# A change to a kernel

A Trainium2 kernel in Tile for eight cores. Each change is traced through the code before it is run; then its result is given, and at the end why.

## The inputs

From the reference program:

~~~python
kernel_name = 'mk_perceiver_d1_seqx_r8_e53472'
~~~

The reference program's inputs, by name, type and shape, before any split over the cores:

~~~text
x: bfloat16 [32, 64, 128]
ctx_1024: bfloat16 [32, 1601, 128]
L0_xattn_Wq: bfloat16 [128, 128]
L0_xattn_bq: bfloat16 [128]
L0_xattn_Wk: bfloat16 [128, 128]
L0_xattn_bk: bfloat16 [128]
L0_xattn_Wv: bfloat16 [128, 128]
L0_xattn_bv: bfloat16 [128]
L0_xattn_Wo: bfloat16 [128, 128]
L0_attn_w_qkv: bfloat16 [128, 384]
L0_attn_b_qkv: bfloat16 [384]
L0_attn_a_q: bfloat16 [8, 16]
L0_attn_b_q: bfloat16 [16, 8]
L0_attn_a_v: bfloat16 [8, 16]
L0_attn_b_v: bfloat16 [16, 8]
L0_attn_w_proj: bfloat16 [128, 128]
L0_attn_b_proj: bfloat16 [128]
L0_ffn_gate_w: bfloat16 [8, 128]
L0_ffn_w1: bfloat16 [8, 512, 128]
L0_ffn_w2: bfloat16 [8, 128, 512]
L0_ffn_w3: bfloat16 [8, 512, 128]
~~~

## The kernel

This version passes the check below.

~~~python
import concourse.bass as bass
from concourse import mybir
from concourse.kernels.custom_comms.mesh import tile_mesh_allgather_device
F32 = mybir.dt.float32
BF = mybir.dt.bfloat16
AF = mybir.ActivationFunctionType
ALU = mybir.AluOpType
AX = mybir.AxisListType
B, N, E, H, M = 4, 64, 128, 16, 1601
SCALE = 8 ** -0.5
SHIFT = -60.0
KAPQ, KAPK = 6.5, 8.0
SHARD = ("core_a", "core_b", "hbm")
def input_shard_spec():
    return {"x": (SHARD, None, None), "ctx_1024": (SHARD, None, None)}
def bc(ap, axis, n):
    return ap.unsqueeze(axis).broadcast_to([*ap.shape[:axis], n, *ap.shape[axis:]])
class K:
    def __init__(self, tc, ins, outs):
        self.tc, self.nc, self.ins, self.outs = tc, tc.nc, ins, outs
        self.uid = 0
    def sb(self, shape, dt, name, tag=None, bufs=None):
        kw = {}
        if bufs:
            kw["bufs"] = bufs
        return self.pool.tile(shape, dt, name=name, tag=tag or name, **kw)
    def pm(self, shape, dt=F32):
        return self.psm.tile(shape, dt, name="pm", tag="pm")
    def load(self):
        nc, ins = self.nc, self.ins
        q2 = nc.scalar
        self.xin = self.sb([128, 2, E], BF, "xin")
        q2.dma_start(out=self.xin[:], in_=ins["x"].rearrange("(g b) n d -> (b n) g d", b=2))
        self.wnat = self.sb([128, 4, E], BF, "wnat")
        for i, k in enumerate(("Wk", "Wq", "Wv", "Wo")):
            q2.dma_start(out=self.wnat[:, i, :], in_=ins["L0_xattn_" + k][:, :])
        self.ctxT = [self.sb([128, M], BF, f"ctxT{b}") for b in range(B)]
        for b in range(B):
            for lo, hi in ((0, 512), (512, 1600)) if b == 0 else ((0, 1600),):
                nc.sync.dma_start_transpose(out=self.ctxT[b][:, lo:hi], in_=ins["ctx_1024"][b][lo:hi, :])
        self.ctxL = self.sb([128, B], BF, "ctxL")
        with nc.allow_non_contiguous_dma("last key columns"):
            nc.gpsimd.dma_start(out=self.ctxL[:], in_=ins["ctx_1024"][:, 1600, :].rearrange("b d -> d b"))
            self.bias = self.sb([128, 8], BF, "bias")
            for i, ap in enumerate((ins["L0_xattn_bq"][:], ins["L0_xattn_bv"][:], ins["L0_attn_b_qkv"][0:128], ins["L0_attn_b_qkv"][256:384])):
                nc.gpsimd.dma_start(out=self.bias[:, i : i + 1], in_=ap.rearrange("(p o) -> p o", o=1))
        self.wqkv = self.sb([128, 384], BF, "wqkv")
        nc.gpsimd.dma_start(out=self.wqkv[:], in_=ins["L0_attn_w_qkv"][:, :])
        self.wproj = self.sb([128, E], BF, "wproj")
        nc.gpsimd.dma_start(out=self.wproj[:], in_=ins["L0_attn_w_proj"][:, :])
        self.bproj = self.sb([1, E], BF, "bproj")
        nc.gpsimd.dma_start(out=self.bproj[:], in_=ins["L0_attn_b_proj"].rearrange("(o d) -> o d", o=1))
        self.lora = {}
        for k in ("q", "v"):
            a = self.sb([8, 16], BF, "la" + k)
            b_ = self.sb([16, 8], BF, "lb" + k)
            nc.gpsimd.dma_start(out=a[:], in_=ins["L0_attn_a_" + k][:, :])
            nc.gpsimd.dma_start(out=b_[:], in_=ins["L0_attn_b_" + k][:, :])
            self.lora[k] = (a, b_)
        self.gate = self.sb([8, E], BF, "gate")
        nc.gpsimd.dma_start(out=self.gate[:], in_=ins["L0_ffn_gate_w"][:, :])
        self.w1T = self.sb([128, 4096], BF, "w1T")
        self.w3T = self.sb([128, 4096], BF, "w3T")
        self.w2T = self.sb([128, 4, 1024], BF, "w2T")
        nc.sync.dma_start_transpose(out=self.w1T[:], in_=ins["L0_ffn_w1"].rearrange("e h d -> (e h) d"))
        nc.sync.dma_start_transpose(out=self.w3T[:], in_=ins["L0_ffn_w3"].rearrange("e h d -> (e h) d"))
        nc.sync.dma_start_transpose(out=self.w2T[:], in_=ins["L0_ffn_w2"].rearrange("e d h -> (e d) h"))
    def consts(self):
        nc = self.nc
        g = nc.gpsimd
        self.ident = self.sb([128, 128], BF, "ident")
        g.memset(self.ident[:], 0.0)
        g.affine_select(out=self.ident[:], in_=self.ident[:], pattern=[[-1, 128]], base=0, channel_multiplier=1, compare_op=ALU.not_equal, fill=1.0)
        m16 = self.sb([128, 16], BF, "m16")
        g.memset(m16[:], 1.0)
        g.affine_select(out=m16[:], in_=m16[:], pattern=[[-8, 16]], base=0, channel_multiplier=1, compare_op=ALU.is_ge, fill=0.0)
        g.affine_select(out=m16[:], in_=m16[:], pattern=[[8, 16]], base=7, channel_multiplier=-1, compare_op=ALU.is_ge, fill=0.0)
        self.mask8 = self.sb([128, 8], BF, "mask8")
        nc.vector.tensor_add(self.mask8[:], m16[:, 0:8], m16[:, 8:16])
        self.par = self.sb([128, 2], F32, "par")
        nc.vector.tensor_reduce(out=self.par[:], in_=m16[:].rearrange("p (a b) -> p b a", b=2), axis=AX.X, op=ALU.add)
        self.m16 = m16
        self.half = self.sb([128, 1], F32, "half")
        g.memset(self.half[:], -0.5)
        self.ones = self.sb([1, 128], BF, "ones")
        g.memset(self.ones[:], 1.0)
        self.shift = self.sb([128, 1], F32, "shift")
        g.memset(self.shift[:], SHIFT)
        self.vaug = [self.sb([128, 13, 8, 17], BF, f"vaug{b}") for b in range(B)]
        for b in range(B):
            g.memset(self.vaug[b][:, :, :, 16:17], 1.0)
        self.v2aug = [self.sb([128, 8, 17], BF, f"v2aug{b}") for b in range(2)]
        for b in range(2):
            g.memset(self.v2aug[b][:, :, 16:17], 1.0)
    def prep1(self):
        nc = self.nc
        self.wT = self.sb([128, 4, E], BF, "wT")
        for lo, hi in ((0, 2), (2, 4)):
            ps = self.pm([128, 2, E], BF)
            for i in range(lo, hi):
                nc.tensor.transpose(ps[:, i - lo, :], self.wnat[:, i, :], self.ident[:])
            nc.vector.tensor_copy(self.wT[:, lo:hi, :], ps[:])
        for b in range(B):
            nc.vector.tensor_copy(self.ctxT[b][:, 1600:1601], self.ctxL[:, b : b + 1])
        self.biasf = self.sb([128, 4], F32, "biasf")
        nc.vector.tensor_copy(self.biasf[:], self.bias[:, 0:4])
    def prep2(self):
        nc = self.nc
        self.wo2 = self.sb([128, 2, E], BF, "wo2")
        self.wp2 = self.sb([128, 2, E], BF, "wp2")
        for hh in range(2):
            nc.vector.tensor_scalar(out=self.wo2[:, hh, :], in0=self.wT[:, 3, :], scalar1=self.par[:, hh : hh + 1], scalar2=None, op0=ALU.mult)
            nc.vector.tensor_scalar(out=self.wp2[:, hh, :], in0=self.wproj[:], scalar1=self.par[:, hh : hh + 1], scalar2=None, op0=ALU.mult)
        i8 = self.ident[0:8, 0:8]
        r8 = self.sb([8, 16, 8], BF, "r8")
        nc.vector.tensor_copy(r8[:], bc(i8, 1, 16))
        self.wqv = self.sb([128, 2, E], BF, "wqv")
        self.bqv = self.sb([128, 2], BF, "bqv")
        self.bqf = self.sb([128, 2], F32, "bqf")
        bdm = []
        for i, k in enumerate(("q", "v")):
            a, b_ = self.lora[k]
            ps = self.pm([16, 128])
            nc.tensor.matmul(ps[:], a[:], r8[:].rearrange("p a b -> p (a b)"), start=True, stop=True)
            aT = self.sb([16, 128], BF, "aT" + k)
            nc.vector.tensor_scalar(out=aT[:], in0=ps[:], scalar1=2.0, scalar2=None, op0=ALU.mult)
            bt = self.sb([16, 16, 8], BF, "bt" + k)
            nc.vector.tensor_copy(bt[:], bc(b_[:], 1, 16))
            ps2 = self.pm([128, 128])
            nc.tensor.matmul(ps2[:], aT[:], bt[:].rearrange("p a b -> p (a b)"), start=True, stop=True)
            m = self.sb([128, 16, 8], F32, "bdf" + k)
            nc.vector.tensor_tensor(out=m[:], in0=ps2[:].rearrange("p (a b) -> p a b", b=8), in1=bc(self.m16[:], 2, 8), op=ALU.mult)
            mb = self.sb([128, 128], BF, "bdm" + k)
            nc.vector.tensor_add(mb[:], m[:].rearrange("p a b -> p (a b)"), self.ident[:])
            bdm.append(mb)
            wsl = self.wqkv[:, 0:128] if k == "q" else self.wqkv[:, 256:384]
            ps3 = self.pm([128, 128], BF)
            nc.tensor.transpose(ps3[:], wsl, self.ident[:])
            wt = self.sb([128, 128], BF, "wt" + k)
            nc.vector.tensor_copy(wt[:], ps3[:])
            ps4 = self.pm([128, 130])
            nc.tensor.matmul(ps4[:, 0:128], wt[:], mb[:], start=True, stop=True)
            nc.tensor.matmul(ps4[:, 128:129], mb[:], self.bias[:, 2 + i : 3 + i], start=True, stop=True)
            nc.vector.tensor_copy(self.wqv[:, i, :], ps4[:, 0:128])
            nc.vector.tensor_copy(self.bqv[:, i : i + 1], ps4[:, 128:129])
            nc.vector.tensor_copy(self.bqf[:, i : i + 1], ps4[:, 128:129])
        ps = self.pm([128, 2, E])
        nc.tensor.matmul(ps[:, 0, :], self.bias[:, 1:2].broadcast_to([128, 128]), self.wT[:, 3, :], start=True, stop=True)
        nc.tensor.matmul(ps[:, 1, :], self.bqv[:, 1:2].broadcast_to([128, 128]), self.wproj[:], start=True, stop=False)
        nc.tensor.matmul(ps[:, 1, :], self.ones[:], self.bproj[:], start=False, stop=True)
        self.crow = self.sb([128, 2, E], F32, "crow")
        nc.vector.tensor_copy(self.crow[:], ps[:])
        self.xc = self.sb([128, 2, E], F32, "xc")
        nc.gpsimd.tensor_tensor(self.xc[:], self.xin[:], bc(self.crow[:, 0, :], 1, 2), ALU.add)
        ps = self.pm([128, 8], BF)
        nc.tensor.transpose(ps[:], self.gate[:], self.ident[0:8, 0:8])
        self.gateT = self.sb([128, 8], BF, "gateT")
        nc.vector.tensor_copy(self.gateT[:], ps[:])
    def layernorm(self, x, tag):
        nc = self.nc
        st = self.sb([128, 6], F32, "st" + tag, bufs=2)
        mv = self.sb([128, 2], F32, "mv" + tag, bufs=2)
        nc.vector.bn_stats(st[:], x)
        nc.vector.bn_aggr(mv[:], st[:])
        ve = self.sb([128, 1], F32, "ve" + tag, bufs=2)
        nc.vector.tensor_scalar(out=ve[:], in0=mv[:, 1:2], scalar1=1e-5, scalar2=None, op0=ALU.add)
        rs = self.sb([128, 1], F32, "rs" + tag, bufs=2)
        nc.gpsimd.tensor_tensor(rs[:], ve[:], self.half[:], ALU.pow)
        xn = self.sb([128, E], BF, "xn" + tag, bufs=2)
        nc.vector.tensor_scalar(out=xn[:], in0=x, scalar1=mv[:, 0:1], scalar2=rs[:, 0:1], op0=ALU.subtract, op1=ALU.mult)
        return xn
    def transpose(self, x, tag):
        nc = self.nc
        ps = self.pm([128, 128], BF)
        nc.tensor.transpose(ps[:], x[:], self.ident[:])
        t = self.sb([128, 128], BF, "tp" + tag, bufs=2)
        nc.vector.tensor_copy(t[:], ps[:])
        return t
    def make_bd(self, qps, bias, tag):
        nc = self.nc
        qc = self.sb([128, 128], BF, "qc" + tag, bufs=2)
        nc.vector.tensor_scalar(out=qc[:], in0=qps, scalar1=bias, scalar2=KAPQ, op0=ALU.add, op1=ALU.min)
        out = []
        for bp in range(2):
            bd = self.sb([128, 8, 64], BF, f"bd{tag}{bp}", bufs=2)
            nc.vector.scalar_tensor_tensor(out=bd[:], in0=bc(qc[:, bp * 64 : bp * 64 + 64], 1, 8), scalar=-KAPQ, in1=bc(self.mask8[:], 2, 64), op0=ALU.max, op1=ALU.mult)
            out.append(bd)
        return out
    def q_pair(self, g):
        nc = self.nc
        xn = self.layernorm(self.xin[:, g, :], "a")
        xnT = self.transpose(xn, "a")
        ps = self.pm([128, 128])
        nc.tensor.matmul(ps[:], self.wT[:, 1, :], xnT[:], start=True, stop=True)
        return self.make_bd(ps[:], self.biasf[:, 0:1], "a")
    def kv(self, b):
        nc = self.nc
        kt = self.sb([128, M], BF, f"kt{b}")
        self.kt[b] = kt
        for c0 in range(0, 13, 4):
            lo, hi = c0 * 128, min(M, c0 * 128 + 512)
            ps = self.pm([128, 512])
            nc.tensor.matmul(ps[:, : hi - lo], self.wT[:, 0, :], self.ctxT[b][:, lo:hi], start=True, stop=True)
            nc.vector.tensor_scalar(out=kt[:, lo:hi], in0=ps[:, : hi - lo], scalar1=KAPK, scalar2=-KAPK, op0=ALU.min, op1=ALU.max)
            ps = self.pm([128, 4, 8, 16])
            nch = min(4, 13 - c0)
            for j in range(nch):
                k0, k1 = (c0 + j) * 128, min(M, (c0 + j) * 128 + 128)
                nc.tensor.matmul(ps[: k1 - k0, j].rearrange("p a b -> p (a b)"), self.ctxT[b][:, k0:k1], self.wT[:, 2, :], start=True, stop=True)
            kp = 128 if nch == 4 else 65
            nc.vector.tensor_copy(self.vaug[b][:kp, c0 : c0 + nch, :, 0:16], ps[:kp, :nch])
            yield
    def cross(self, b, bd):
        nc = self.nc
        kt, va = self.kt[b], self.vaug[b]
        bdf = bd[:].rearrange("p a n -> p (a n)")
        po = self.pso.tile([128, 8, 17], F32, name="po", tag="po")
        def av(c, kp, p):
            for hp in range(8):
                nc.tensor.matmul(po[:, hp, :], p[:kp, hp * 128 : hp * 128 + 128], va[:kp, c, hp, :], start=(c == 0 and hp == 0), stop=(c == 12 and hp == 7), skip_group_check=True)
        prev = None
        for c in range(13):
            k0, k1 = c * 128, min(M, c * 128 + 128)
            kp = k1 - k0
            s = self.pss.tile([128, 1024], F32, name="s", tag="s")
            for i in range(2):
                nc.tensor.matmul(s[:kp, i * 512 : i * 512 + 512], kt[64 * i : 64 * i + 64, k0:k1], bdf[64 * i : 64 * i + 64, :], start=True, stop=True)
            p = self.sb([128, 1024], BF, "p", bufs=6)
            nc.scalar.activation(p[:kp, :], s[:kp, :], AF.Exp, scale=SCALE, bias=self.shift[:kp, 0:1])
            if prev:
                av(*prev)
            prev = (c, kp, p)
            yield
        av(*prev)
        self.po[b] = po
    def normalise(self, po, tag):
        nc = self.nc
        rd = self.sb([128, 8], F32, "rd" + tag, bufs=2)
        nc.vector.reciprocal(rd[:], po[:, :, 16])
        on = self.sb([128, 8, 16], BF, "on" + tag, bufs=2)
        nc.vector.tensor_tensor(out=on[:], in0=po[:, :, 0:16], in1=bc(rd[:], 2, 16), op=ALU.mult)
        ps = self.pm([128, 128], BF)
        nc.tensor.transpose(ps[:], on[:].rearrange("p a b -> p (a b)"), self.ident[:])
        t = self.sb([128, 128], BF, "ot" + tag, bufs=2)
        nc.vector.tensor_copy(t[:], ps[:])
        return t
    def project(self, ots, w2):
        nc = self.nc
        ps = self.pm([128, 128])
        for bp in range(2):
            for hh in range(2):
                nc.tensor.matmul(ps[64 * bp : 64 * bp + 64, :], ots[bp][:, hh * 64 : hh * 64 + 64], w2[:, hh, :], start=(hh == 0), stop=(hh == 1))
        return ps
    def tail(self, g):
        nc = self.nc
        ps = self.project([self.ots[2 * g], self.ots[2 * g + 1]], self.wo2)
        x1 = self.sb([128, E], F32, "x1", bufs=2)
        nc.vector.tensor_add(x1[:], ps[:], self.xc[:, g, :])
        xn = self.layernorm(x1[:], "b")
        x1c = self.sb([128, E], F32, "x1c", bufs=2)
        nc.gpsimd.tensor_tensor(x1c[:], x1[:], self.crow[:, 1, :], ALU.add)
        xnT = self.transpose(xn, "b")
        ps = self.pm([128, 3, 128])
        nc.tensor.matmul(ps[:, 0, :], self.wqv[:, 0, :], xnT[:], start=True, stop=True)
        nc.tensor.matmul(ps[:, 1, :], self.wqkv[:, 128:256], xnT[:], start=True, stop=True)
        nc.tensor.matmul(ps[:, 2, :], xnT[:], self.wqv[:, 1, :], start=True, stop=True)
        bd = self.make_bd(ps[:, 0, :], self.bqf[:, 0:1], "b")
        kc = self.sb([128, 128], BF, "kc", bufs=2)
        nc.vector.tensor_scalar(out=kc[:], in0=ps[:, 1, :], scalar1=KAPK, scalar2=-KAPK, op0=ALU.min, op1=ALU.max)
        va = self.v2aug[g]
        nc.vector.tensor_copy(va[:, :, 0:16], ps[:, 2, :].rearrange("p (a b) -> p a b", b=16))
        yield
        s = self.pss.tile([128, 1024], F32, name="s", tag="s")
        for bp in range(2):
            for i in range(2):
                nc.tensor.matmul(s[64 * bp : 64 * bp + 64, i * 512 : i * 512 + 512], kc[64 * i : 64 * i + 64, bp * 64 : bp * 64 + 64], bd[bp][64 * i : 64 * i + 64].rearrange("p a n -> p (a n)"), start=True, stop=True)
        p = self.sb([128, 1024], BF, "p", bufs=6)
        nc.scalar.activation(p[:], s[:], AF.Exp, scale=SCALE, bias=self.shift[:, 0:1])
        ots = []
        for bp in range(2):
            po = self.pm([128, 8, 17])
            for hp in range(8):
                nc.tensor.matmul(po[:, hp, :], p[64 * bp : 64 * bp + 64, hp * 128 : hp * 128 + 128], va[64 * bp : 64 * bp + 64, hp, :], start=(hp == 0), stop=(hp == 7), skip_group_check=True)
            ots.append(self.normalise(po, "b"))
        yield
        ps = self.project(ots, self.wp2)
        x2 = self.sb([128, E], F32, "x2", bufs=2)
        nc.vector.tensor_add(x2[:], ps[:], x1c[:])
        xn2 = self.layernorm(x2[:], "c")
        xT = self.transpose(xn2, "c")
        ps = self.pm([128, 8])
        nc.tensor.matmul(ps[:], xT[:], self.gateT[:], start=True, stop=True)
        sc = self.sb([128, 8], F32, "sc", bufs=2)
        nc.vector.tensor_copy(sc[:], ps[:])
        top = self.sb([128, 8], F32, "top", bufs=2)
        nc.vector.max(top[:], sc[:])
        nm1 = self.sb([128, 1], F32, "nm1", bufs=2)
        nc.vector.tensor_scalar(out=nm1[:], in0=top[:, 0:1], scalar1=-1.0, scalar2=None, op0=ALU.mult)
        ex = self.sb([128, 8], F32, "ex", bufs=2)
        nc.scalar.activation(ex[:], sc[:], AF.Exp, bias=nm1[:, 0:1])
        em = self.sb([128, 8], F32, "em", bufs=2)
        nc.vector.scalar_tensor_tensor(out=em[:], in0=sc[:], scalar=top[:, 1:2], in1=ex[:], op0=ALU.is_ge, op1=ALU.mult)
        sm = self.sb([128, 1], F32, "sm", bufs=2)
        nc.vector.reduce_sum(out=sm[:], in_=em[:], axis=AX.X)
        rs = self.sb([128, 1], F32, "rsm", bufs=2)
        nc.vector.reciprocal(rs[:], sm[:])
        cw = self.sb([128, 8], F32, "cw", bufs=2)
        nc.vector.tensor_scalar(out=cw[:], in0=em[:], scalar1=rs[:, 0:1], scalar2=0.5, op0=ALU.mult, op1=ALU.mult)
        yield
        acc = x2
        for e in range(8):
            s = self.pss.tile([128, 1024], F32, name="s", tag="s")
            for w, off in ((self.w1T, 0), (self.w3T, 512)):
                for c in range(4):
                    nc.tensor.matmul(s[:, off + c * 128 : off + c * 128 + 128], w[:, e * 512 + c * 128 : e * 512 + c * 128 + 128], xT[:], start=True, stop=True)
            th = self.sb([128, 512], BF, "th", bufs=2)
            nc.scalar.activation(th[:], s[:, 0:512], AF.Tanh, scale=0.5)
            u = self.sb([128, 512], BF, "u", bufs=2)
            nc.vector.scalar_tensor_tensor(out=u[:], in0=th[:], scalar=1.0, in1=s[:, 0:512], op0=ALU.add, op1=ALU.mult)
            h = self.sb([128, 512], BF, "h", bufs=2)
            nc.vector.tensor_tensor(out=h[:], in0=u[:], in1=s[:, 512:1024], op=ALU.mult)
            py = self.pm([128, 128])
            for c in range(4):
                nc.tensor.matmul(py[:], h[:, c * 128 : c * 128 + 128], self.w2T[:, c, e * 128 : e * 128 + 128], start=(c == 0), stop=(c == 3))
            if e < 7:
                nacc = self.sb([128, E], F32, "acc", bufs=2)
            else:
                nacc = None
            nc.vector.scalar_tensor_tensor(out=(self.res[:, g, :] if e == 7 else nacc[:]), in0=py[:], scalar=cw[:, e : e + 1], in1=acc[:], op0=ALU.mult, op1=ALU.add)
            acc = nacc
            yield
    def run(self):
        tc, nc = self.tc, self.nc
        with tc.sbuf_pool(name="sb", bufs=1) as self.pool, tc.psum_pool(name="pss", bufs=2) as self.pss, tc.psum_pool(name="pso", bufs=1) as self.pso, tc.psum_pool(name="psm", bufs=3) as self.psm:
            self.res = self.sb([128, 2, E], BF, "res")
            self.every = self.sb([128, 8, 2, E], BF, "every")
            self.kt, self.po, self.ots = {}, {}, {}
            self.load()
            self.consts()
            self.prep1()
            bds = {0: self.q_pair(0)}
            kvs = [self.kv(b) for b in range(B)]
            next(kvs[0])
            tails = []
            for b in range(B):
                g = b // 2
                if g not in bds:
                    bds[g] = self.q_pair(g)
                for c, _ in enumerate(self.cross(b, bds[g][b % 2])):
                    if c % 4 == 0:
                        if c < 12:
                            next(kvs[b], None)
                        elif b + 1 < B:
                            next(kvs[b + 1], None)
                    if b == 0 and c == 4:
                        self.prep2()
                    for t in tails:
                        next(t, None)
                self.ots[b] = self.normalise(self.po[b], "x")
                if b % 2 == 1:
                    tails.append(self.tail(g))
            for t in tails:
                for _ in t:
                    pass
            tile_mesh_allgather_device(tc, self.every[:], self.res[:], "R p g f -> S p R g f", replica_groups=[list(range(8))])
            for g in range(2):
                nc.sync.dma_start(out=self.outs[0].rearrange("(r g b) n d -> (b n) g r d", g=2, b=2)[:, g], in_=self.every[:, :, g, :])
def kernel(tc, ins, outs):
    K(tc, ins, outs).run()
~~~

## The check

Each version is built for the chip and then run in the instruction-level simulator with its race detector on. The run must end, and the outputs must be finite and agree with the reference within bounds. A version can fail by a data race, a semaphore race, a deadlock, NaN or inf, wrong values, a read of memory that it has not written, or a refusal by the build. The simulator fills memory that was never written with NaN and refuses most reads of bytes that still belong to an earlier tile. Tile gives a tile its slot at its first write; tiles of one tag take their slots in the order in which the code first writes them, while other ready work may be reordered; a deadlock over slots is found when the kernel is built.

## Change 1, to the kernel above

~~~diff
--- before.py
+++ after.py
@@ -24,50 +24,63 @@
         if bufs:
             kw["bufs"] = bufs
         return self.pool.tile(shape, dt, name=name, tag=tag or name, **kw)
+    def pkv(self, shape, dt=F32):
+        return self.psk.tile(shape, dt, name="pk", tag="pk")
     def pm(self, shape, dt=F32):
         return self.psm.tile(shape, dt, name="pm", tag="pm")
     def load(self):
         nc, ins = self.nc, self.ins
-        q2 = nc.scalar
+        nc.scalar.preload_act_table_set("exp_and_others")
+        self.ctxT = [self.sb([128, M], BF, f"ctxT{b}") for b in range(B)]
         self.xin = self.sb([128, 2, E], BF, "xin")
-        q2.dma_start(out=self.xin[:], in_=ins["x"].rearrange("(g b) n d -> (b n) g d", b=2))
         self.wnat = self.sb([128, 4, E], BF, "wnat")
-        for i, k in enumerate(("Wk", "Wq", "Wv", "Wo")):
-            q2.dma_start(out=self.wnat[:, i, :], in_=ins["L0_xattn_" + k][:, :])
-        self.ctxT = [self.sb([128, M], BF, f"ctxT{b}") for b in range(B)]
-        for b in range(B):
-            for lo, hi in ((0, 512), (512, 1600)) if b == 0 else ((0, 1600),):
-                nc.sync.dma_start_transpose(out=self.ctxT[b][:, lo:hi], in_=ins["ctx_1024"][b][lo:hi, :])
-        self.ctxL = self.sb([128, B], BF, "ctxL")
-        with nc.allow_non_contiguous_dma("last key columns"):
-            nc.gpsimd.dma_start(out=self.ctxL[:], in_=ins["ctx_1024"][:, 1600, :].rearrange("b d -> d b"))
-            self.bias = self.sb([128, 8], BF, "bias")
-            for i, ap in enumerate((ins["L0_xattn_bq"][:], ins["L0_xattn_bv"][:], ins["L0_attn_b_qkv"][0:128], ins["L0_attn_b_qkv"][256:384])):
-                nc.gpsimd.dma_start(out=self.bias[:, i : i + 1], in_=ap.rearrange("(p o) -> p o", o=1))
+        self.rows = self.sb([16, E], BF, "rows")
         self.wqkv = self.sb([128, 384], BF, "wqkv")
-        nc.gpsimd.dma_start(out=self.wqkv[:], in_=ins["L0_attn_w_qkv"][:, :])
         self.wproj = self.sb([128, E], BF, "wproj")
-        nc.gpsimd.dma_start(out=self.wproj[:], in_=ins["L0_attn_w_proj"][:, :])
         self.bproj = self.sb([1, E], BF, "bproj")
-        nc.gpsimd.dma_start(out=self.bproj[:], in_=ins["L0_attn_b_proj"].rearrange("(o d) -> o d", o=1))
+        self.w1T = self.sb([128, 4096], BF, "w1T")
+        self.w3T = self.sb([128, 4096], BF, "w3T")
+        self.w2T = self.sb([128, 4, 1024], BF, "w2T")
+        def ctx(b, lo, hi):
+            nc.sync.dma_start_transpose(out=self.ctxT[b][:, lo:hi], in_=ins["ctx_1024"][b][lo:hi, :])
+        def wl(q, i, k):
+            q.dma_start(out=self.wnat[:, i, :], in_=ins["L0_xattn_" + k][:, :])
+        nc.scalar.dma_start(out=self.xin[:], in_=ins["x"].rearrange("(g b) n d -> (b n) g d", b=2))
+        ctx(0, 0, 512)
+        wl(nc.scalar, 0, "Wk")
+        wl(nc.scalar, 1, "Wq")
+        wl(nc.scalar, 2, "Wv")
+        ctx(0, 512, 1600)
+        g = nc.gpsimd
+        self.consts0()
+        g.dma_start(out=self.rows[0:4, :], in_=ins["ctx_1024"][:, 1600, :])
+        row = lambda n, lo, hi, at: g.dma_start(out=self.rows[at : at + (hi - lo) // 128, :], in_=ins[n][lo:hi].rearrange("(o d) -> o d", d=128))
+        row("L0_xattn_bq", 0, 128, 4)
+        self.consts1()
+        row("L0_xattn_bv", 0, 128, 5)
+        row("L0_attn_b_qkv", 0, 128, 6)
+        row("L0_attn_b_qkv", 256, 384, 7)
+        g.dma_start(out=self.rows[8:16, :], in_=ins["L0_ffn_gate_w"][:, :])
+        wl(g, 3, "Wo")
+        g.dma_start(out=self.wqkv[:], in_=ins["L0_attn_w_qkv"][:, :])
+        g.dma_start(out=self.wproj[:], in_=ins["L0_attn_w_proj"][:, :])
+        g.dma_start(out=self.bproj[:], in_=ins["L0_attn_b_proj"].rearrange("(o d) -> o d", o=1))
         self.lora = {}
         for k in ("q", "v"):
             a = self.sb([8, 16], BF, "la" + k)
             b_ = self.sb([16, 8], BF, "lb" + k)
-            nc.gpsimd.dma_start(out=a[:], in_=ins["L0_attn_a_" + k][:, :])
-            nc.gpsimd.dma_start(out=b_[:], in_=ins["L0_attn_b_" + k][:, :])
+            g.dma_start(out=a[:], in_=ins["L0_attn_a_" + k][:, :])
+            g.dma_start(out=b_[:], in_=ins["L0_attn_b_" + k][:, :])
             self.lora[k] = (a, b_)
-        self.gate = self.sb([8, E], BF, "gate")
-        nc.gpsimd.dma_start(out=self.gate[:], in_=ins["L0_ffn_gate_w"][:, :])
-        self.w1T = self.sb([128, 4096], BF, "w1T")
-        self.w3T = self.sb([128, 4096], BF, "w3T")
-        self.w2T = self.sb([128, 4, 1024], BF, "w2T")
+        for b in range(1, B):
+            ctx(b, 0, 1600)
         nc.sync.dma_start_transpose(out=self.w1T[:], in_=ins["L0_ffn_w1"].rearrange("e h d -> (e h) d"))
         nc.sync.dma_start_transpose(out=self.w3T[:], in_=ins["L0_ffn_w3"].rearrange("e h d -> (e h) d"))
         nc.sync.dma_start_transpose(out=self.w2T[:], in_=ins["L0_ffn_w2"].rearrange("e d h -> (e d) h"))
-    def consts(self):
-        nc = self.nc
-        g = nc.gpsimd
+    def consts0(self):
+        g = self.nc.gpsimd
+        self.half = self.sb([128, 1], F32, "half")
+        g.memset(self.half[:], -0.5)
         self.ident = self.sb([128, 128], BF, "ident")
         g.memset(self.ident[:], 0.0)
         g.affine_select(out=self.ident[:], in_=self.ident[:], pattern=[[-1, 128]], base=0, channel_multiplier=1, compare_op=ALU.not_equal, fill=1.0)
@@ -75,87 +88,95 @@
         g.memset(m16[:], 1.0)
         g.affine_select(out=m16[:], in_=m16[:], pattern=[[-8, 16]], base=0, channel_multiplier=1, compare_op=ALU.is_ge, fill=0.0)
         g.affine_select(out=m16[:], in_=m16[:], pattern=[[8, 16]], base=7, channel_multiplier=-1, compare_op=ALU.is_ge, fill=0.0)
-        self.mask8 = self.sb([128, 8], BF, "mask8")
-        nc.vector.tensor_add(self.mask8[:], m16[:, 0:8], m16[:, 8:16])
-        self.par = self.sb([128, 2], F32, "par")
-        nc.vector.tensor_reduce(out=self.par[:], in_=m16[:].rearrange("p (a b) -> p b a", b=2), axis=AX.X, op=ALU.add)
         self.m16 = m16
-        self.half = self.sb([128, 1], F32, "half")
-        g.memset(self.half[:], -0.5)
+    def consts1(self):
+        g = self.nc.gpsimd
         self.ones = self.sb([1, 128], BF, "ones")
         g.memset(self.ones[:], 1.0)
-        self.shift = self.sb([128, 1], F32, "shift")
-        g.memset(self.shift[:], SHIFT)
         self.vaug = [self.sb([128, 13, 8, 17], BF, f"vaug{b}") for b in range(B)]
         for b in range(B):
             g.memset(self.vaug[b][:, :, :, 16:17], 1.0)
         self.v2aug = [self.sb([128, 8, 17], BF, f"v2aug{b}") for b in range(2)]
         for b in range(2):
             g.memset(self.v2aug[b][:, :, 16:17], 1.0)
-    def prep1(self):
-        nc = self.nc
-        self.wT = self.sb([128, 4, E], BF, "wT")
-        for lo, hi in ((0, 2), (2, 4)):
-            ps = self.pm([128, 2, E], BF)
-            for i in range(lo, hi):
-                nc.tensor.transpose(ps[:, i - lo, :], self.wnat[:, i, :], self.ident[:])
-            nc.vector.tensor_copy(self.wT[:, lo:hi, :], ps[:])
+    def masks(self):
+        nc = self.nc
+        m16 = self.m16
+        self.mask8 = self.sb([128, 8], BF, "mask8")
+        nc.vector.tensor_add(self.mask8[:], m16[:, 0:8], m16[:, 8:16])
+        self.par = self.sb([128, 2], F32, "par")
+        nc.vector.tensor_reduce(out=self.par[:], in_=m16[:].rearrange("p (a b) -> p b a", b=2), axis=AX.X, op=ALU.add)
+    def prep_w(self, i):
+        nc = self.nc
+        ps = self.pm([128, E], BF)
+        nc.tensor.transpose(ps[:], self.wnat[:, i, :], self.ident[:])
+        nc.vector.tensor_copy(self.wT[:, i, :], ps[:])
+    def prep_rows(self):
+        nc = self.nc
+        ps = self.pm([128, 16], BF)
+        nc.tensor.transpose(ps[:], self.rows[:], self.ident[0:16, 0:16])
+        self.cols = self.sb([128, 16], BF, "cols")
+        nc.vector.tensor_copy(self.cols[:], ps[:])
+        self.gateT = self.cols[:, 8:16]
+        self.biasf = self.sb([128, 4], F32, "biasf")
+        nc.vector.tensor_copy(self.biasf[:], self.cols[:, 4:8])
         for b in range(B):
-            nc.vector.tensor_copy(self.ctxT[b][:, 1600:1601], self.ctxL[:, b : b + 1])
-        self.biasf = self.sb([128, 4], F32, "biasf")
-        nc.vector.tensor_copy(self.biasf[:], self.bias[:, 0:4])
+            nc.vector.tensor_copy(self.ctxT[b][:, 1600:1601], self.cols[:, b : b + 1])
     def prep2(self):
         nc = self.nc
+        self.prep_w(3)
+        yield
         self.wo2 = self.sb([128, 2, E], BF, "wo2")
         self.wp2 = self.sb([128, 2, E], BF, "wp2")
         for hh in range(2):
             nc.vector.tensor_scalar(out=self.wo2[:, hh, :], in0=self.wT[:, 3, :], scalar1=self.par[:, hh : hh + 1], scalar2=None, op0=ALU.mult)
             nc.vector.tensor_scalar(out=self.wp2[:, hh, :], in0=self.wproj[:], scalar1=self.par[:, hh : hh + 1], scalar2=None, op0=ALU.mult)
+        yield
         i8 = self.ident[0:8, 0:8]
         r8 = self.sb([8, 16, 8], BF, "r8")
         nc.vector.tensor_copy(r8[:], bc(i8, 1, 16))
         self.wqv = self.sb([128, 2, E], BF, "wqv")
         self.bqv = self.sb([128, 2], BF, "bqv")
         self.bqf = self.sb([128, 2], F32, "bqf")
-        bdm = []
         for i, k in enumerate(("q", "v")):
             a, b_ = self.lora[k]
+            bt = self.sb([16, 16, 8], BF, "bt" + k)
+            nc.vector.tensor_copy(bt[:], bc(b_[:], 1, 16))
+            yield
             ps = self.pm([16, 128])
             nc.tensor.matmul(ps[:], a[:], r8[:].rearrange("p a b -> p (a b)"), start=True, stop=True)
             aT = self.sb([16, 128], BF, "aT" + k)
             nc.vector.tensor_scalar(out=aT[:], in0=ps[:], scalar1=2.0, scalar2=None, op0=ALU.mult)
-            bt = self.sb([16, 16, 8], BF, "bt" + k)
-            nc.vector.tensor_copy(bt[:], bc(b_[:], 1, 16))
+            yield
             ps2 = self.pm([128, 128])
             nc.tensor.matmul(ps2[:], aT[:], bt[:].rearrange("p a b -> p (a b)"), start=True, stop=True)
             m = self.sb([128, 16, 8], F32, "bdf" + k)
             nc.vector.tensor_tensor(out=m[:], in0=ps2[:].rearrange("p (a b) -> p a b", b=8), in1=bc(self.m16[:], 2, 8), op=ALU.mult)
             mb = self.sb([128, 128], BF, "bdm" + k)
             nc.vector.tensor_add(mb[:], m[:].rearrange("p a b -> p (a b)"), self.ident[:])
-            bdm.append(mb)
             wsl = self.wqkv[:, 0:128] if k == "q" else self.wqkv[:, 256:384]
+            yield
             ps3 = self.pm([128, 128], BF)
             nc.tensor.transpose(ps3[:], wsl, self.ident[:])
             wt = self.sb([128, 128], BF, "wt" + k)
             nc.vector.tensor_copy(wt[:], ps3[:])
+            yield
             ps4 = self.pm([128, 130])
             nc.tensor.matmul(ps4[:, 0:128], wt[:], mb[:], start=True, stop=True)
-            nc.tensor.matmul(ps4[:, 128:129], mb[:], self.bias[:, 2 + i : 3 + i], start=True, stop=True)
+            nc.tensor.matmul(ps4[:, 128:129], mb[:], self.cols[:, 6 + i : 7 + i], start=True, stop=True)
             nc.vector.tensor_copy(self.wqv[:, i, :], ps4[:, 0:128])
             nc.vector.tensor_copy(self.bqv[:, i : i + 1], ps4[:, 128:129])
             nc.vector.tensor_copy(self.bqf[:, i : i + 1], ps4[:, 128:129])
+            yield
         ps = self.pm([128, 2, E])
-        nc.tensor.matmul(ps[:, 0, :], self.bias[:, 1:2].broadcast_to([128, 128]), self.wT[:, 3, :], start=True, stop=True)
+        nc.tensor.matmul(ps[:, 0, :], self.cols[:, 5:6].broadcast_to([128, 128]), self.wT[:, 3, :], start=True, stop=True)
         nc.tensor.matmul(ps[:, 1, :], self.bqv[:, 1:2].broadcast_to([128, 128]), self.wproj[:], start=True, stop=False)
         nc.tensor.matmul(ps[:, 1, :], self.ones[:], self.bproj[:], start=False, stop=True)
         self.crow = self.sb([128, 2, E], F32, "crow")
         nc.vector.tensor_copy(self.crow[:], ps[:])
         self.xc = self.sb([128, 2, E], F32, "xc")
         nc.gpsimd.tensor_tensor(self.xc[:], self.xin[:], bc(self.crow[:, 0, :], 1, 2), ALU.add)
-        ps = self.pm([128, 8], BF)
-        nc.tensor.transpose(ps[:], self.gate[:], self.ident[0:8, 0:8])
-        self.gateT = self.sb([128, 8], BF, "gateT")
-        nc.vector.tensor_copy(self.gateT[:], ps[:])
+        yield
     def layernorm(self, x, tag):
         nc = self.nc
         st = self.sb([128, 6], F32, "st" + tag, bufs=2)
@@ -166,15 +187,15 @@
         nc.vector.tensor_scalar(out=ve[:], in0=mv[:, 1:2], scalar1=1e-5, scalar2=None, op0=ALU.add)
         rs = self.sb([128, 1], F32, "rs" + tag, bufs=2)
         nc.gpsimd.tensor_tensor(rs[:], ve[:], self.half[:], ALU.pow)
+        yield
         xn = self.sb([128, E], BF, "xn" + tag, bufs=2)
         nc.vector.tensor_scalar(out=xn[:], in0=x, scalar1=mv[:, 0:1], scalar2=rs[:, 0:1], op0=ALU.subtract, op1=ALU.mult)
-        return xn
-    def transpose(self, x, tag):
-        nc = self.nc
+        yield
         ps = self.pm([128, 128], BF)
-        nc.tensor.transpose(ps[:], x[:], self.ident[:])
+        nc.tensor.transpose(ps[:], xn[:], self.ident[:])
         t = self.sb([128, 128], BF, "tp" + tag, bufs=2)
         nc.vector.tensor_copy(t[:], ps[:])
+        yield
         return t
     def make_bd(self, qps, bias, tag):
         nc = self.nc
@@ -185,24 +206,24 @@
             bd = self.sb([128, 8, 64], BF, f"bd{tag}{bp}", bufs=2)
             nc.vector.scalar_tensor_tensor(out=bd[:], in0=bc(qc[:, bp * 64 : bp * 64 + 64], 1, 8), scalar=-KAPQ, in1=bc(self.mask8[:], 2, 64), op0=ALU.max, op1=ALU.mult)
             out.append(bd)
+            yield
         return out
     def q_pair(self, g):
         nc = self.nc
-        xn = self.layernorm(self.xin[:, g, :], "a")
-        xnT = self.transpose(xn, "a")
+        xnT = yield from self.layernorm(self.xin[:, g, :], "a")
         ps = self.pm([128, 128])
         nc.tensor.matmul(ps[:], self.wT[:, 1, :], xnT[:], start=True, stop=True)
-        return self.make_bd(ps[:], self.biasf[:, 0:1], "a")
+        self.bds[g] = yield from self.make_bd(ps[:], self.biasf[:, 0:1], "a")
     def kv(self, b):
         nc = self.nc
-        kt = self.sb([128, M], BF, f"kt{b}")
-        self.kt[b] = kt
+        kt = self.kt[b] = self.sb([128, M], BF, f"kt{b}")
         for c0 in range(0, 13, 4):
             lo, hi = c0 * 128, min(M, c0 * 128 + 512)
-            ps = self.pm([128, 512])
+            ps = self.pkv([128, 512])
             nc.tensor.matmul(ps[:, : hi - lo], self.wT[:, 0, :], self.ctxT[b][:, lo:hi], start=True, stop=True)
             nc.vector.tensor_scalar(out=kt[:, lo:hi], in0=ps[:, : hi - lo], scalar1=KAPK, scalar2=-KAPK, op0=ALU.min, op1=ALU.max)
-            ps = self.pm([128, 4, 8, 16])
+            yield
+            ps = self.pkv([128, 4, 8, 16])
             nch = min(4, 13 - c0)
             for j in range(nch):
                 k0, k1 = (c0 + j) * 128, min(M, (c0 + j) * 128 + 128)
@@ -210,35 +231,34 @@
             kp = 128 if nch == 4 else 65
             nc.vector.tensor_copy(self.vaug[b][:kp, c0 : c0 + nch, :, 0:16], ps[:kp, :nch])
             yield
-    def cross(self, b, bd):
-        nc = self.nc
-        kt, va = self.kt[b], self.vaug[b]
-        bdf = bd[:].rearrange("p a n -> p (a n)")
-        po = self.pso.tile([128, 8, 17], F32, name="po", tag="po")
-        def av(c, kp, p):
-            for hp in range(8):
-                nc.tensor.matmul(po[:, hp, :], p[:kp, hp * 128 : hp * 128 + 128], va[:kp, c, hp, :], start=(c == 0 and hp == 0), stop=(c == 12 and hp == 7), skip_group_check=True)
-        prev = None
-        for c in range(13):
-            k0, k1 = c * 128, min(M, c * 128 + 128)
-            kp = k1 - k0
-            s = self.pss.tile([128, 1024], F32, name="s", tag="s")
-            for i in range(2):
-                nc.tensor.matmul(s[:kp, i * 512 : i * 512 + 512], kt[64 * i : 64 * i + 64, k0:k1], bdf[64 * i : 64 * i + 64, :], start=True, stop=True)
-            p = self.sb([128, 1024], BF, "p", bufs=6)
-            nc.scalar.activation(p[:kp, :], s[:kp, :], AF.Exp, scale=SCALE, bias=self.shift[:kp, 0:1])
-            if prev:
-                av(*prev)
-            prev = (c, kp, p)
-            yield
-        av(*prev)
-        self.po[b] = po
-    def normalise(self, po, tag):
+    def scores(self, b, c):
+        nc = self.nc
+        k0, k1 = c * 128, min(M, c * 128 + 128)
+        kp = k1 - k0
+        bdf = self.bds[b // 2][b % 2][:].rearrange("p a n -> p (a n)")
+        s = self.pss.tile([128, 1024], F32, name="s", tag="s")
+        for i in range(2):
+            nc.tensor.matmul(s[:kp, i * 512 : i * 512 + 512], self.kt[b][64 * i : 64 * i + 64, k0:k1], bdf[64 * i : 64 * i + 64, :], start=True, stop=True)
+        return s, kp
+    def exp(self, s, kp):
+        p = self.sb([128, 1024], BF, "p", bufs=6)
+        self.nc.scalar.activation(p[:kp, :], s[:kp, :], AF.Exp, scale=SCALE, bias=SHIFT)
+        return p
+    def av(self, b, c, kp, p):
+        if c == 0:
+            self.po[b] = self.pso.tile([128, 8, 17], F32, name="po", tag="po")
+        po = self.po[b]
+        for hp in range(8):
+            self.nc.tensor.matmul(po[:, hp, :], p[:kp, hp * 128 : hp * 128 + 128], self.vaug[b][:kp, c, hp, :], start=(c == 0 and hp == 0), stop=(c == 12 and hp == 7), skip_group_check=True)
+    def normalise1(self, po, tag):
         nc = self.nc
         rd = self.sb([128, 8], F32, "rd" + tag, bufs=2)
         nc.vector.reciprocal(rd[:], po[:, :, 16])
         on = self.sb([128, 8, 16], BF, "on" + tag, bufs=2)
         nc.vector.tensor_tensor(out=on[:], in0=po[:, :, 0:16], in1=bc(rd[:], 2, 16), op=ALU.mult)
+        return on
+    def normalise2(self, on, tag):
+        nc = self.nc
         ps = self.pm([128, 128], BF)
         nc.tensor.transpose(ps[:], on[:].rearrange("p a b -> p (a b)"), self.ident[:])
         t = self.sb([128, 128], BF, "ot" + tag, bufs=2)
@@ -256,48 +276,54 @@
         ps = self.project([self.ots[2 * g], self.ots[2 * g + 1]], self.wo2)
         x1 = self.sb([128, E], F32, "x1", bufs=2)
         nc.vector.tensor_add(x1[:], ps[:], self.xc[:, g, :])
-        xn = self.layernorm(x1[:], "b")
+        xnT = yield from self.layernorm(x1[:], "b")
         x1c = self.sb([128, E], F32, "x1c", bufs=2)
         nc.gpsimd.tensor_tensor(x1c[:], x1[:], self.crow[:, 1, :], ALU.add)
-        xnT = self.transpose(xn, "b")
         ps = self.pm([128, 3, 128])
         nc.tensor.matmul(ps[:, 0, :], self.wqv[:, 0, :], xnT[:], start=True, stop=True)
         nc.tensor.matmul(ps[:, 1, :], self.wqkv[:, 128:256], xnT[:], start=True, stop=True)
         nc.tensor.matmul(ps[:, 2, :], xnT[:], self.wqv[:, 1, :], start=True, stop=True)
-        bd = self.make_bd(ps[:, 0, :], self.bqf[:, 0:1], "b")
         kc = self.sb([128, 128], BF, "kc", bufs=2)
         nc.vector.tensor_scalar(out=kc[:], in0=ps[:, 1, :], scalar1=KAPK, scalar2=-KAPK, op0=ALU.min, op1=ALU.max)
+        bd = yield from self.make_bd(ps[:, 0, :], self.bqf[:, 0:1], "b")
         va = self.v2aug[g]
         nc.vector.tensor_copy(va[:, :, 0:16], ps[:, 2, :].rearrange("p (a b) -> p a b", b=16))
         yield
-        s = self.pss.tile([128, 1024], F32, name="s", tag="s")
-        for bp in range(2):
-            for i in range(2):
-                nc.tensor.matmul(s[64 * bp : 64 * bp + 64, i * 512 : i * 512 + 512], kc[64 * i : 64 * i + 64, bp * 64 : bp * 64 + 64], bd[bp][64 * i : 64 * i + 64].rearrange("p a n -> p (a n)"), start=True, stop=True)
-        p = self.sb([128, 1024], BF, "p", bufs=6)
-        nc.scalar.activation(p[:], s[:], AF.Exp, scale=SCALE, bias=self.shift[:, 0:1])
-        ots = []
+        p = self.sb([128, 1024], BF, "p2", bufs=2)
+        s = [self.pm([128, 512]) for i in range(2)]
+        for i in range(2):
+            for bp in range(2):
+                nc.tensor.matmul(s[i][64 * bp : 64 * bp + 64, :], kc[64 * i : 64 * i + 64, bp * 64 : bp * 64 + 64], bd[bp][64 * i : 64 * i + 64].rearrange("p a n -> p (a n)"), start=True, stop=True)
+        for i in range(2):
+            nc.scalar.activation(p[:, i * 512 : i * 512 + 512], s[i][:], AF.Exp, scale=SCALE, bias=SHIFT)
+        yield
+        ons = []
         for bp in range(2):
             po = self.pm([128, 8, 17])
             for hp in range(8):
                 nc.tensor.matmul(po[:, hp, :], p[64 * bp : 64 * bp + 64, hp * 128 : hp * 128 + 128], va[64 * bp : 64 * bp + 64, hp, :], start=(hp == 0), stop=(hp == 7), skip_group_check=True)
-            ots.append(self.normalise(po, "b"))
+            ons.append(self.normalise1(po, "b"))
+            yield
+        ots = []
+        for bp in range(2):
+            ots.append(self.normalise2(ons[bp], "b"))
         yield
         ps = self.project(ots, self.wp2)
         x2 = self.sb([128, E], F32, "x2", bufs=2)
         nc.vector.tensor_add(x2[:], ps[:], x1c[:])
-        xn2 = self.layernorm(x2[:], "c")
-        xT = self.transpose(xn2, "c")
+        xT = yield from self.layernorm(x2[:], "c")
         ps = self.pm([128, 8])
-        nc.tensor.matmul(ps[:], xT[:], self.gateT[:], start=True, stop=True)
+        nc.tensor.matmul(ps[:], xT[:], self.gateT, start=True, stop=True)
         sc = self.sb([128, 8], F32, "sc", bufs=2)
         nc.vector.tensor_copy(sc[:], ps[:])
         top = self.sb([128, 8], F32, "top", bufs=2)
         nc.vector.max(top[:], sc[:])
         nm1 = self.sb([128, 1], F32, "nm1", bufs=2)
         nc.vector.tensor_scalar(out=nm1[:], in0=top[:, 0:1], scalar1=-1.0, scalar2=None, op0=ALU.mult)
+        yield
         ex = self.sb([128, 8], F32, "ex", bufs=2)
         nc.scalar.activation(ex[:], sc[:], AF.Exp, bias=nm1[:, 0:1])
+        yield
         em = self.sb([128, 8], F32, "em", bufs=2)
         nc.vector.scalar_tensor_tensor(out=em[:], in0=sc[:], scalar=top[:, 1:2], in1=ex[:], op0=ALU.is_ge, op1=ALU.mult)
         sm = self.sb([128, 1], F32, "sm", bufs=2)
@@ -306,64 +332,130 @@
         nc.vector.reciprocal(rs[:], sm[:])
         cw = self.sb([128, 8], F32, "cw", bufs=2)
         nc.vector.tensor_scalar(out=cw[:], in0=em[:], scalar1=rs[:, 0:1], scalar2=0.5, op0=ALU.mult, op1=ALU.mult)
-        yield
-        acc = x2
+        self.moe_in[g] = (x2, xT, cw)
+        yield
+    def moe_up(self, g, e, big):
+        nc = self.nc
+        xT = self.moe_in[g][1]
+        if big:
+            s = self.pss.tile([128, 1024], F32, name="s", tag="s")
+            ab = (s[:, 0:512], s[:, 512:1024])
+        else:
+            ab = (self.pm([128, 512])[:], self.pm([128, 512])[:])
+        for w, t in zip((self.w1T, self.w3T), ab):
+            for c in range(4):
+                nc.tensor.matmul(t[:, c * 128 : c * 128 + 128], w[:, e * 512 + c * 128 : e * 512 + c * 128 + 128], xT[:], start=True, stop=True)
+        return ab
+    def moe_act(self, ab):
+        th = self.sb([128, 512], BF, "th", bufs=2)
+        self.nc.scalar.activation(th[:], ab[0], AF.Tanh, scale=0.5)
+        return th
+    def moe_mul(self, ab, th):
+        nc = self.nc
+        u = self.sb([128, 512], BF, "u", bufs=2)
+        nc.vector.scalar_tensor_tensor(out=u[:], in0=th[:], scalar=1.0, in1=ab[0], op0=ALU.add, op1=ALU.mult)
+        h = self.sb([128, 512], BF, "h", bufs=2)
+        nc.vector.tensor_tensor(out=h[:], in0=u[:], in1=ab[1], op=ALU.mult)
+        return h
+    def moe_down(self, g, e, h):
+        nc = self.nc
+        py = self.pkv([128, 128])
+        for c in range(4):
+            nc.tensor.matmul(py[:], h[:, c * 128 : c * 128 + 128], self.w2T[:, c, e * 128 : e * 128 + 128], start=(c == 0), stop=(c == 3))
+        x2, _, cw = self.moe_in[g]
+        src = x2 if e == 0 else self.acc[g]
+        dst = self.sb([128, E], F32, "acc", bufs=2) if e < 7 else None
+        nc.vector.scalar_tensor_tensor(out=(dst[:] if dst else self.res[:, g, :]), in0=py[:], scalar=cw[:, e : e + 1], in1=src[:], op0=ALU.mult, op1=ALU.add)
+        self.acc[g] = dst
+    def moe_slow(self, g):
         for e in range(8):
-            s = self.pss.tile([128, 1024], F32, name="s", tag="s")
-            for w, off in ((self.w1T, 0), (self.w3T, 512)):
-                for c in range(4):
-                    nc.tensor.matmul(s[:, off + c * 128 : off + c * 128 + 128], w[:, e * 512 + c * 128 : e * 512 + c * 128 + 128], xT[:], start=True, stop=True)
-            th = self.sb([128, 512], BF, "th", bufs=2)
-            nc.scalar.activation(th[:], s[:, 0:512], AF.Tanh, scale=0.5)
-            u = self.sb([128, 512], BF, "u", bufs=2)
-            nc.vector.scalar_tensor_tensor(out=u[:], in0=th[:], scalar=1.0, in1=s[:, 0:512], op0=ALU.add, op1=ALU.mult)
-            h = self.sb([128, 512], BF, "h", bufs=2)
-            nc.vector.tensor_tensor(out=h[:], in0=u[:], in1=s[:, 512:1024], op=ALU.mult)
-            py = self.pm([128, 128])
-            for c in range(4):
-                nc.tensor.matmul(py[:], h[:, c * 128 : c * 128 + 128], self.w2T[:, c, e * 128 : e * 128 + 128], start=(c == 0), stop=(c == 3))
-            if e < 7:
-                nacc = self.sb([128, E], F32, "acc", bufs=2)
-            else:
-                nacc = None
-            nc.vector.scalar_tensor_tensor(out=(self.res[:, g, :] if e == 7 else nacc[:]), in0=py[:], scalar=cw[:, e : e + 1], in1=acc[:], op0=ALU.mult, op1=ALU.add)
-            acc = nacc
-            yield
+            ab = self.moe_up(g, e, False)
+            yield
+            th = self.moe_act(ab)
+            yield
+            h = self.moe_mul(ab, th)
+            yield
+            self.moe_down(g, e, h)
+    def moe_fast(self, g):
+        ab = self.moe_up(g, 0, True)
+        for e in range(8):
+            th = self.moe_act(ab)
+            nab = self.moe_up(g, e + 1, True) if e < 7 else None
+            h = self.moe_mul(ab, th)
+            self.moe_down(g, e, h)
+            ab = nab
+    def finish_batch(self, b):
+        on = self.normalise1(self.po[b], "x")
+        yield
+        self.ots[b] = self.normalise2(on, "x")
+        yield
     def run(self):
         tc, nc = self.tc, self.nc
-        with tc.sbuf_pool(name="sb", bufs=1) as self.pool, tc.psum_pool(name="pss", bufs=2) as self.pss, tc.psum_pool(name="pso", bufs=1) as self.pso, tc.psum_pool(name="psm", bufs=3) as self.psm:
+        with tc.sbuf_pool(name="sb", bufs=1) as self.pool, tc.psum_pool(name="pss", bufs=2) as self.pss, tc.psum_pool(name="pso", bufs=1) as self.pso, tc.psum_pool(name="psk", bufs=1) as self.psk, tc.psum_pool(name="psm", bufs=2) as self.psm:
             self.res = self.sb([128, 2, E], BF, "res")
-            self.every = self.sb([128, 8, 2, E], BF, "every")
-            self.kt, self.po, self.ots = {}, {}, {}
-            self.load()
-            self.consts()
-            self.prep1()
-            bds = {0: self.q_pair(0)}
-            kvs = [self.kv(b) for b in range(B)]
-            next(kvs[0])
-            tails = []
-            for b in range(B):
-                g = b // 2
-                if g not in bds:
-                    bds[g] = self.q_pair(g)
-                for c, _ in enumerate(self.cross(b, bds[g][b % 2])):
-                    if c % 4 == 0:
-                        if c < 12:
-                            next(kvs[b], None)
-                        elif b + 1 < B:
-                            next(kvs[b + 1], None)
-                    if b == 0 and c == 4:
-                        self.prep2()
-                    for t in tails:
-                        next(t, None)
-                self.ots[b] = self.normalise(self.po[b], "x")
-                if b % 2 == 1:
-                    tails.append(self.tail(g))
-            for t in tails:
-                for _ in t:
-                    pass
-            tile_mesh_allgather_device(tc, self.every[:], self.res[:], "R p g f -> S p R g f", replica_groups=[list(range(8))])
+            self.every = [self.sb([128, 8, E], BF, f"every{g}") for g in range(2)]
+            self.wT = self.sb([128, 4, E], BF, "wT")
+            self.kt, self.po, self.ots, self.bds, self.moe_in, self.acc = {}, {}, {}, {}, {}, {}
+            with tc.manual_schedule():
+                self.body()
             for g in range(2):
-                nc.sync.dma_start(out=self.outs[0].rearrange("(r g b) n d -> (b n) g r d", g=2, b=2)[:, g], in_=self.every[:, :, g, :])
+                tile_mesh_allgather_device(tc, self.every[g][:], self.res[:, g, :], "R p f -> S p R f", replica_groups=[list(range(8))])
+                nc.sync.dma_start(out=self.outs[0].rearrange("(r g b) n d -> (b n) g r d", g=2, b=2)[:, g], in_=self.every[g][:])
+    def body(self):
+        self.load()
+        self.masks()
+        q0 = self.q_pair(0)
+        next(q0)
+        self.prep_w(0)
+        next(q0)
+        self.prep_w(1)
+        next(q0)
+        self.prep_rows()
+        for _ in q0:
+            pass
+        kvg = (x for b in range(B) for x in self.kv(b))
+        next(kvg)
+        self.prep_w(2)
+        next(kvg)
+        def fillers():
+            yield from self.prep2()
+            yield from self.q_pair(1)
+            while 1 not in self.done:
+                yield
+            yield from self.tail(0)
+            yield from self.moe_slow(0)
+        fg = fillers()
+        self.done = set()
+        chunks = [(b, c) for b in range(B) for c in range(13)]
+        s = self.scores(*chunks[0])
+        prev = None
+        urgent = None
+        for t, (b, c) in enumerate(chunks):
+            p = self.exp(*s)
+            cur = (b, c, s[1], p)
+            if t + 1 < len(chunks):
+                s = self.scores(*chunks[t + 1])
+            if prev:
+                self.av(*prev)
+                if prev[1] == 12:
+                    urgent = self.finish_batch(prev[0])
+            prev = cur
+            next(kvg, None)
+            if urgent:
+                try:
+                    next(urgent)
+                except StopIteration:
+                    urgent = None
+                    self.done.add(b - 1)
+            for _ in range(2):
+                next(fg, None)
+        self.av(*prev)
+        for _ in self.finish_batch(3):
+            pass
+        for _ in fg:
+            pass
+        for _ in self.tail(1):
+            pass
+        self.moe_fast(1)
 def kernel(tc, ins, outs):
     K(tc, ins, outs).run()
~~~

### Trace

1. The hunks in order.
- `load`: an `exp_and_others` preload. `ctxL`, `bias` and `gate` become rows of `rows` [16,128]. DMAs are reordered and the constants are interleaved with them.
- `consts` splits into `consts0`, `consts1` and `masks`; the `shift` tile goes.
- `prep1` becomes `prep_w(i)` and `prep_rows`, which makes `cols` [128,16] by one transpose. `gateT` is now a slice of `cols`.
- `prep2`, `layernorm`, `make_bd` and `q_pair` become generators.
- `kv` uses a new PSUM tag `pk`; `cross` becomes `scores`, `exp` and `av`; the bias is the float `SHIFT`.
- `normalise` splits in two. `tail` takes its scores from two `pm` tiles; the expert loop becomes `moe_slow` and `moe_fast`.
- `run`: pools `pss` 2, `pso` 1, `psk` 1, `psm` 2; `every` splits in two; `body` runs under `tc.manual_schedule()`.

2. PSUM space. `pss` holds two [128,1024] F32 tiles, 4 KiB each, so 4 banks. `pso`, `psk` and `psm` take 1, 1 and 2. The total is 8, the count the Trainium skill gives per partition. It fits exactly, with `pm` cut from 3 slots to 2.

3. Rows. Does each row land where it is read? Context rows go to 0:4, `bq` to 4, `bv` to 5, qkv biases to 6 and 7, the gate to 8:16. After the transpose, `cols[:, b]` is the last key, `cols[:, 4]` is read as `biasf[:, 0:1]`, `cols[:, 5:6]` is `bv`, `cols[:, 6 + i]` are the qkv biases, and `cols[:, 8:16]` is the gate. All 16 rows are written before the transpose. `ident` is written in `consts0`, before any transpose. This closes.

4. Prologue. `next(q0)` three times reaches the transposed layernorm. `prep_w(0)`, `prep_w(1)` and `prep_rows` come between, so `wT[:, 1]` and `biasf` are written before the last part of `q0`. `mask8` comes from `masks()`. The first `next(kvg)` needs `wT[:, 0]`; `prep_w(2)` precedes the second, which needs `wT[:, 2]`. Closed by the order of calls.

5. Are keys and values ready in time? `kv` yields 8 times per batch, 32 in all; steps 0 and 1 precede the loop and step t+2 runs at trip t. Chunk 4 is scored at t=3 and needs step 2, run at t=0. Its values are step 3, at t=1, and `av` for it comes at t=5. Batch 1 starts at step 8, at t=6, and is scored at t=12. Batch 3 is finished at t=29, ten trips or so before its first use. Each `pk` tile is read in the step that writes it. Fine.

6. Is `bds[1]` ready for chunk 26, scored at t=25? `prep2` yields 2 + 5·2 + 1 = 13 times and `q_pair(1)` 3 + 2 = 5 times. At two filler steps per trip, 18 steps end near t=9. Ready.

7. Bias operand. `bias=SHIFT` replaces a [128,1] tile. The Trainium skill's ScalarE page gives scale and bias as immediates or per-partition pointers, so the engine takes it; whether the builder takes any float is not shown.

8. Now `pm`, with 2 slots and two users interleaved in the loop: the fillers and `urgent`. Which filler tiles stay live across a `yield`? In `tail`, `ps` [128,3,128] is live over the yields of `make_bd` (one slot). The two score tiles `s` are read by `exp` before the next yield. In `moe_slow`, `ab = self.moe_up(g, e, False)` takes two `pm` tiles, then `yield`, `moe_act`, `yield`, and only `moe_mul` makes their last reads (`in1=ab[0]`, `in1=ab[1]`). So both slots are held over two yields.

9. Can `normalise2`, which takes a `pm` tile, fall in that window? `finish_batch(b)` is created at the trip whose `prev` has c=12: t=13, 26, 39. `normalise1` runs in that trip, `normalise2` in the next, StopIteration in the one after. For batch 1 that is t=26, 27, 28; at t=28 b=2, so `self.done.add(b - 1)` adds 1. The fillers come after `urgent` in the trip, so `tail(0)` starts with the first filler step of t=28.

10. Count the yields from there, k=1 first. Layernorm b: 1, 2, 3. `make_bd`: 4, 5. After `va`: 6. After the exp: 7. The two `ons`: 8, 9. After `ots`: 10. Layernorm c: 11, 12, 13. After `nm1`: 14. After `ex`: 15. After `moe_in`: 16. `moe_slow` e=0: up 17, act 18, mul 19. e=1: down with up 20, act 21, mul 22. e=2: down with up 23, act 24, mul 25.

11. Trips 28 to 39 are 12 trips and 24 steps, so at the end of t=39 the code stands after k=24: both `ab` tiles of e=2 are written, tanh is issued, `moe_mul` is not. At t=40 `next(urgent)` comes before the filler steps and runs `normalise2` of batch 2: `ps = self.pm([128, 128], BF)`, a transpose into it, then a VectorE copy.

12. What must release a slot? Either `ab` tile is freed only after the `u` and `h` instructions of `moe_mul`, which the code writes at k=25, later in t=40. VectorE has the copy of `normalise2` before `u` and `h`. The copy waits for the transpose; the transpose waits for a `pm` slot; the slot waits for `u` or `h`; those stand behind the copy on VectorE, which the Trainium skill calls strict FIFO. `tc.manual_schedule()` by its name keeps written order, so nothing moves `moe_mul` forward. That closes a cycle.

13. Do other windows matter? At t=27 the fillers idle in the `while` loop, and at t=13 and 14 likewise. After the loop, filler step 41 is past by t=48, so `finish_batch(3)` finds both slots free. `moe_fast` uses `pss`: two `s` tiles live, the older last read by `moe_mul` before the next `moe_up`. The one collision is at t=40.

14. Output. Two gathers of [128,128] into `every[g]` [128,8,128] keep the g, r indexing of the store. No fault there.

15. Weighing: the cycle at t=40 follows from fixed counts and does not depend on timing; it hangs only on written order being kept. A builder refusal of the float bias is possible but unsupported by the lines. The forecast is a slot deadlock, found when the kernel is built.

Verdict before the run: it deadlocks (chance of passing: 14 in 100).

### Result

The version deadlocked.

~~~text
concourse.bass_interp.DeadlockException: Deadlock detected!
Tile pm_1181 (needed by I-1182, InstMatmult from kernel.py::263) is waiting for a slot of tag 'pm' (without tag= or offset=, a tile's tag is its name) of pool 'psm' (bufs=2); all of that tag's slots are held by pm_1155, pm_1156.
If the tiles on a line above must be live at the same time, raise bufs= for their tag or give some of them another tag.
Core 0, ins I-1184, InstTensorCopy from kernel.py::265 deadlocked waiting for instruction I-1182, InstMatmult from kernel.py::263 to complete in instruction I-1184
Core 0, ins I-1186, InstTensorScalarPtr from kernel.py::356 deadlocked waiting for instruction I-1184, InstTensorCopy from kernel.py::265 to start in instruction I-1186
Core 0, ins I-1188, InstTensorTensor from kernel.py::358 deadlocked waiting for instruction I-1186, InstTensorScalarPtr from kernel.py::356 to complete in instruction I-1188
Core 0, ins I-1190, InstMatmult from kernel.py::364 deadlocked waiting for instruction I-1188, InstTensorTensor from kernel.py::358 to complete in instruction I-1190
Core 0, ins I-1190, InstMatmult from kernel.py::364 deadlocked waiting for instruction I-1182, InstMatmult from kernel.py::263 to start in instruction I-1190
Core 0, ins I-1191, InstMatmult from kernel.py::364 deadlocked waiting for instruction I-1188, InstTensorTensor from kernel.py::358 to complete in instruction I-1191
Core 0, ins I-1191, InstMatmult from kernel.py::364 deadlocked waiting for instruction I-1190, InstMatmult from kernel.py::364 to start in instruction I-1191
Core 0, ins I-1192, InstMatmult from kernel.py::364 deadlocked waiting for instruction I-1191, InstMatmult from kernel.py::364 to start in instruction I-1192
Core 0, ins I-1193, InstMatmult from kernel.py::364 deadlocked waiting 
~~~

## Trying a fix

Step 12 found this: `pm_1181`, needed by I-1182 (line 263), is `normalise2`'s tile. `pm_1155` and `pm_1156` are the two `ab` tiles, whose readers at lines 356 and 358 stand behind the copy I-1184. Tag `pk` is never held over a yield.

~~~diff
--- before.py
+++ after.py
@@ -260,5 +260,5 @@
     def normalise2(self, on, tag):
         nc = self.nc
-        ps = self.pm([128, 128], BF)
+        ps = self.pkv([128, 128], BF)
         nc.tensor.transpose(ps[:], on[:].rearrange("p a b -> p (a b)"), self.ident[:])
         t = self.sb([128, 128], BF, "ot" + tag, bufs=2)
~~~

`kv` and `moe_down` write and read each `pk` tile between two yields, so its one slot always frees through earlier instructions. The tile takes 256 bytes per partition of an existing bank, and the total stays at 8 banks. After the change only fillers take `pm` tiles in the loop. What remains is a fault hidden behind the deadlock, chiefly in the two gathers, the row loads or the values; nothing in the lines points to one. Chance of passing: 82 in 100.

The patched version passed the check.

The run confirms the slot cycle and that nothing else in change 1 fails the check; it did not run on a chip. The patch cures the fault. It also moves `tail`'s own two `normalise2` calls, which were no part of the cycle, so their transposes now share one slot instead of two: the second must wait for the first's copy. Issuing `moe_mul` before `moe_slow` yields was another place to mend.

## Why change 1 failed

The rule, shown by the message, is that a tag's new tile needs a slot that no earlier tile still holds; here the last readers that would free one stand behind the waiter. In the kernel before the change the expert tiles came from `pss` and were written and read between two yields, while `psm` had three slots, so no `pm` tile of an expert waited across a `normalise`.

On a chip. The build stops while the instructions are being ordered, so no program exists and nothing reaches a chip.

The trace in hindsight. The forecast was right. Steps 8 to 12 decided it, and their counts stand when recounted: 16 yields in `tail`, `moe_slow` from 17, 24 filler steps from t=28 to the end of t=39.

Step 12 rested the kept order on the name `tc.manual_schedule()`, a guess. The message supports it: the `u` instruction waits for the copy "to start". Step 7's doubt about the float bias is settled, since the patched version keeps `bias=SHIFT` and passes; the eight banks of step 2 are kept there too.

To carry over. When a kernel is cut into generators that a manual schedule interleaves, list for each tag the tiles held across a `yield`, and check that no other generator can ask for more slots than the tag has left before the instructions that free them are issued.
